# A change to a kernel

A Trainium2 kernel in Tile for eight cores. Each change is traced through the code before it is run; then its result is given, and at the end why.

## The inputs

From the reference program:

~~~python
kernel_name = 'mk_conv_seq_d1_conv_nchw512_r2_6f6ea7'
_drawn_inputs = setup_float32
def setup_float32(seed: int=0):
    np.random.seed(seed)
    _w = jnp.asarray
    def _rec_inputs():
        import jax
        import jax.numpy as jnp
        _gk = jax.random.key(0)
        x = 7.22e-05 + 1 * jax.random.normal(jax.random.fold_in(_gk, 1), (4, 256, 32, 32), jnp.float32)
        return x
    x = _rec_inputs()
    def _L0_conv_setup():
        import jax, jax.numpy as jnp
        import numpy as np
        N_HEADS = 4
        N_GROUPS = 32
        EPS = 1e-05
        def _group_norm(x, w, b):
            bsz, c, h, wd = x.shape
            xg = x.reshape(bsz, N_GROUPS, c // N_GROUPS, h, wd)
            mean = xg.mean(axis=(2, 3, 4), keepdims=True)
            var = xg.var(axis=(2, 3, 4), keepdims=True)
            xg = (xg - mean) * jax.lax.rsqrt(var + EPS)
            x = xg.reshape(bsz, c, h, wd)
            return x * w[None, :, None, None] + b[None, :, None, None]
        def _conv1x1(x, w, b):
            return jnp.einsum('bchw,oc->bohw', x, w) + b[None, :, None, None]
        key = jax.random.key(0)
        ks = jax.random.split(key, 6)
        c = 256
        x = jax.random.normal(ks[0], (4, c, 32, 32), dtype=jnp.float32)
        s = 1.0 / np.sqrt(c)
        wq = jax.random.normal(ks[1], (c, c), dtype=jnp.float32) * s
        wk = jax.random.normal(ks[2], (c, c), dtype=jnp.float32) * s
        wv = jax.random.normal(ks[3], (c, c), dtype=jnp.float32) * s
        wp = jax.random.normal(ks[4], (c, c), dtype=jnp.float32) * s
        zeros = jnp.zeros((c,), dtype=jnp.float32)
        return {'x': x, 'gn_w': jnp.ones((c,), dtype=jnp.float32), 'gn_b': zeros, 'wq': wq, 'bq': zeros, 'wk': wk, 'bk': zeros, 'wv': wv, 'bv': zeros, 'wp': wp, 'bp': zeros}
    _L0_conv_all = _L0_conv_setup()
    _L0_conv_in = {k: v for k, v in _L0_conv_all.items() if k in ('gn_w', 'gn_b', 'wq', 'bq', 'wk', 'bk', 'wv', 'bv', 'wp', 'bp')}
    del _L0_conv_all
    return {'x': x, 'L0_conv_gn_w': _L0_conv_in['gn_w'], 'L0_conv_gn_b': _L0_conv_in['gn_b'], 'L0_conv_wq': _L0_conv_in['wq'], 'L0_conv_bq': _L0_conv_in['bq'], 'L0_conv_wk': _L0_conv_in['wk'], 'L0_conv_bk': _L0_conv_in['bk'], 'L0_conv_wv': _L0_conv_in['wv'], 'L0_conv_bv': _L0_conv_in['bv'], 'L0_conv_wp': _L0_conv_in['wp'], 'L0_conv_bp': _L0_conv_in['bp']}
def setup_float32(seed=0):
    import zlib
    import numpy as np
    out = dict(_drawn_inputs(seed))
    spreads = {'L0_conv_gn_w': (1.0, 0.2),
     'L0_conv_gn_b': (0.0, 0.1),
     'L0_conv_bq': (0.0, 0.8),
     'L0_conv_bk': (0.0, 0.8),
     'L0_conv_bv': (0.0, 0.1),
     'L0_conv_bp': (0.0, 0.1)}
    factors = {}
    for name, (base, spread) in spreads.items():
        noise = np.random.default_rng([zlib.crc32(name.encode()), seed]).standard_normal(out[name].shape)
        drawn = base * np.exp(spread * noise) if base else spread * noise
        out[name] = jnp.asarray(drawn.astype(out[name].dtype))
    for name, factor in factors.items():
        out[name] = (out[name] * factor).astype(out[name].dtype)
    return out
def setup_inputs():
    return {k: jnp.asarray(v).astype(jnp.bfloat16) for k, v in setup_float32(0).items()}
~~~

## The kernel

This version passes the check below.

~~~python
import concourse.bass as bass
import concourse.mybir as mybir
from concourse.libnrt import PhysicalAddress, get_dma_mask_from_physical, logical_to_physical_core_id
BF = mybir.dt.bfloat16
F32 = mybir.dt.float32
AF = mybir.ActivationFunctionType
ALU = mybir.AluOpType
ET = mybir.EngineType
C = 256
T = 1024
NB = 4
EPS = 1e-5
def input_shard_spec():
    return {
        "x": (("core_a", "core_b"), None, None, None),
        "L0_conv_wq": ("hbm", None),
        "L0_conv_wk": ("hbm", None),
        "L0_conv_wv": ("hbm", None),
        "L0_conv_bq": ("hbm",),
        "L0_conv_bk": ("hbm",),
        "L0_conv_bv": ("hbm",),
    }
def kernel(tc, ins, outs):
    nc = tc.nc
    x = ins["x"][:, :, :, :].rearrange("b (ct p) h w -> (b ct) p (h w)", p=128)
    out_v = outs[0][:, :, :, :].rearrange("b (ct p) h w -> p (b ct) (h w)", p=128)
    from contextlib import ExitStack
    with ExitStack() as st:
        cp = st.enter_context(tc.tile_pool(name="cp", bufs=1))
        pp = st.enter_context(tc.tile_pool(name="pp", bufs=4))
        sp = st.enter_context(tc.tile_pool(name="spsum", bufs=3, space=bass.MemoryType.PSUM))
        mp = st.enter_context(tc.tile_pool(name="mpsum", bufs=2, space=bass.MemoryType.PSUM))
        pieces = [(i, 0, 2) for i in range(NB - 1)] + [(NB - 1, 0, 1), (NB - 1, 1, 2)]
        recv = [cp.tile([128, 4, c1 - c0, 256], BF, name=f"recv{i}_{c0}") for i, c0, c1 in pieces]
        arecv = cp.tile([128, NB, 128], BF, name="arecv")
        cc = st.enter_context(
            tc.collective(replica_groups=[list(range(8))], shared_outs=[arecv[:]] + [r[:] for r in recv], sems=2 + NB)
        )
        st.enter_context(tc.manual_schedule(engines={ET.PE, ET.Activation, ET.DVE}))
        mine = nc.tensor.partition_id() % 2
        theirs = 1 - mine
        xt = cp.tile([128, 2, T], BF, name="xt")
        vrow = cp.tile([6, 128], BF, name="vrow")
        vrow2 = cp.tile([3, 128], BF, name="vrow2")
        wn = {n: cp.tile([128, C], BF, name=n + "_n") for n in ("wq", "wk", "wv")}
        wpn = cp.tile([128, 2, C], BF, name="wp_n")
        def ld_x(eng, ct, hh):
            eng.dma_start(out=xt[:, ct, hh * 512 : hh * 512 + 512], in_=x[ct][:, hh * 512 : hh * 512 + 512])
        def ld_w(eng, n):
            eng.dma_start(out=wn[n][:], in_=ins["L0_conv_" + n][:, :])
        def ld_v(eng, n, r, k):
            eng.dma_start(out=vrow[r : r + k, :], in_=ins["L0_conv_" + n][:].rearrange("(k p) -> k p", p=128))
        def ld_v2(eng, n, r, k):
            eng.dma_start(out=vrow2[r : r + k, :], in_=ins["L0_conv_" + n][:].rearrange("(k p) -> k p", p=128))
        nc.scalar.preload_act_table(AF.Sqrt)
        ld_x(nc.sync, 0, 0)
        ld_x(nc.scalar, 0, 1)
        ld_x(nc.sync, 1, 0)
        ld_x(nc.scalar, 1, 1)
        ld_w(nc.sync, "wk")
        ld_w(nc.sync, "wq")
        ld_w(nc.sync, "wv")
        ld_v(nc.sync, "bq", 4, 1)
        ld_v(nc.sync, "bk", 5, 1)
        nc.sync.dma_start(out=wpn[:], in_=ins["L0_conv_wp"][:, :].rearrange("(ot p) c -> p ot c", p=128))
        warm = cp.tile([128, 512], BF, name="warm")
        ident = cp.tile([128, 128], BF, name="ident")
        nc.vector.memset(ident[:], 1.0)
        gmat = cp.tile([128, 128], F32, name="gmat")
        nc.vector.memset(gmat[:], 0.125)
        nc.vector.memset(warm[:], 0.0)
        epsc = cp.tile([128, 1], F32, name="epsc")
        nc.vector.memset(epsc[:], EPS)
        nc.gpsimd.affine_select(out=ident[:], in_=ident[:], compare_op=ALU.is_equal, fill=0.0, base=0, pattern=[[-1, 128]], channel_multiplier=1)
        g3 = gmat[:].rearrange("p (g e) -> p g e", e=8)
        nc.gpsimd.affine_select(out=g3, in_=g3, compare_op=ALU.is_ge, fill=0.0, base=0, pattern=[[-8, 16], [0, 8]], channel_multiplier=1)
        nc.gpsimd.affine_select(out=g3, in_=g3, compare_op=ALU.is_ge, fill=0.0, base=7, pattern=[[8, 16], [0, 8]], channel_multiplier=-1)
        ld_v(nc.gpsimd, "gn_w", 0, 2)
        ld_v(nc.gpsimd, "gn_b", 2, 2)
        ld_v2(nc.gpsimd, "bv", 0, 1)
        ld_v2(nc.gpsimd, "bp", 1, 2)
        v_sb = cp.tile([128, 8, 2, 65], BF, name="v_sb")
        nc.gpsimd.memset(v_sb[:, :, :, 64:65], 1.0)
        wps = mp.tile([128, 512], F32, name="m")
        def spin(n, cols, off=0):
            for _ in range(n):
                nc.tensor.matmul(wps[:, 0:cols], lhsT=warm[:, 0:128], rhs=warm[:, 0:cols], start=True, stop=True)
        for off in (mine, theirs):
            nc.tensor.matmul(wps[:, 0:128], lhsT=warm[:, 0:128], rhs=warm[:, bass.ds(off * 128, 128)], start=True, stop=True)
        spin(5, 512)
        st6 = cp.tile([128, 3, 6], F32, name="st6")
        mv = cp.tile([128, 2, 2], F32, name="mv")
        s2 = cp.tile([128, 2], F32, name="s2")
        sm = cp.tile([128, 2, 2], F32, name="sm")
        junk = cp.tile([128, 2, 512], BF, name="junk")
        def second_moment(out, ct):
            nc.vector.scalar_tensor_tensor(out=out, in0=mv[:, ct, 0:1], scalar=mv[:, ct, 0:1], in1=mv[:, ct, 1:2], op0=ALU.mult, op1=ALU.add)
        nc.vector.bn_stats(out=st6[:, 0, :], in_=xt[:, 0, 0:512])
        nc.vector.bn_aggr(out=mv[:, 0, :], in_=st6[:, 0, :])
        nc.scalar.activation(junk[:, 0, :], xt[:, 0, 512:1024], AF.Copy, scale=1.0 / 1024, accum_out=s2[:, 0:1])
        nc.scalar.activation(junk[:, 1, :], xt[:, 0, 512:1024], AF.Square, scale=1024.0**-0.5, accum_out=s2[:, 1:2])
        nc.vector.bn_stats(out=st6[:, 1, :], in_=xt[:, 1, 0:512])
        nc.vector.bn_stats(out=st6[:, 2, :], in_=xt[:, 1, 512:1024])
        second_moment(mv[:, 0, 1:2], 0)
        nc.vector.bn_aggr(out=mv[:, 1, :], in_=st6[:, 1:3, :].rearrange("p a b -> p (a b)"))
        nc.vector.scalar_tensor_tensor(out=sm[:, 0, :], in0=mv[:, 0, :], scalar=0.5, in1=s2[:], op0=ALU.mult, op1=ALU.add)
        second_moment(sm[:, 1, 1:2], 1)
        nc.vector.tensor_copy(sm[:, 1, 0:1], mv[:, 1, 0:1])
        gps = mp.tile([128, 2, 2], F32, name="m")
        wT = sp.tile([128, 2, 3, 128], BF, name="s")
        for w, n in enumerate(("wk", "wq", "wv")):
            for ct in range(2):
                nc.tensor.transpose(wT[:, ct, w, :], wn[n][:, ct * 128 : ct * 128 + 128], ident[:])
        spin(1, 256)
        nc.tensor.matmul(gps[:].rearrange("p a b -> p (a b)"), lhsT=gmat[:], rhs=sm[:].rearrange("p a b -> p (a b)"), start=True, stop=True)
        vps = sp.tile([128, 6], BF, name="s")
        nc.tensor.transpose(vps[:], vrow[:], ident[0:6, 0:6])
        wr = cp.tile([128, 2, 3, 128], BF, name="wr")
        wt = cp.tile([128, 2, 3, 128], BF, name="wt")
        nvar = cp.tile([128, 2], F32, name="nvar")
        std = cp.tile([128, 2], F32, name="std")
        rstd = cp.tile([128, 2], F32, name="rstd")
        xn = cp.tile([128, 2, T], BF, name="xn")
        vcol = cp.tile([128, 6], F32, name="vcol")
        vcol2 = cp.tile([128, 3], F32, name="vcol2")
        gbb = cp.tile([128, 2], BF, name="gbb")
        def centre(ct, hh):
            sl = slice(hh * 512, hh * 512 + 512)
            nc.vector.tensor_scalar(out=xn[:, ct, sl], in0=xt[:, ct, sl], scalar1=gps[:, ct, 0:1], scalar2=None, op0=ALU.subtract)
        for ct in range(2):
            nc.vector.tensor_scalar(out=nvar[:, ct : ct + 1], in0=gps[:, ct, 0:1], scalar1=gps[:, ct, 0:1], scalar2=gps[:, ct, 1:2], op0=ALU.mult, op1=ALU.subtract)
        nc.scalar.copy(wr[:], wT[:])
        nc.scalar.activation(std[:], nvar[:], AF.Sqrt, scale=-1.0, bias=epsc[:])
        nc.scalar.copy(vcol[:], vps[:])
        nc.scalar.copy(gbb[:], vps[:, 2:4])
        nc.scalar.preload_act_table(AF.Exp)
        centre(0, 0)
        centre(1, 0)
        nc.vector.reciprocal(rstd[:], std[:])
        def scale_w(eng, ct, lo, hi):
            eng.tensor_scalar(out=wt[:, ct, lo:hi, :], in0=wr[:, ct, lo:hi, :], scalar1=rstd[:, ct : ct + 1], scalar2=vcol[:, ct : ct + 1], op0=ALU.mult, op1=ALU.mult)
        scale_w(nc.vector, 0, 0, 2)
        scale_w(nc.vector, 1, 0, 2)
        spin(20, 128)
        bps = mp.tile([128, 3], F32, name="m")
        for k, w in enumerate((1, 0, 2)):
            for ct in range(2):
                nc.tensor.matmul(bps[:, k : k + 1], lhsT=wr[:, ct, w, :], rhs=gbb[:, ct : ct + 1], start=(k == 0 and ct == 0), stop=(k == 2 and ct == 1), skip_group_check=True)
        bias = cp.tile([128, 3], F32, name="bias")
        nc.vector.tensor_tensor(out=bias[:, 0:2], in0=bps[:, 0:2], in1=vcol[:, 4:6], op=ALU.add)
        centre(0, 1)
        centre(1, 1)
        for ct in range(2):
            scale_w(nc.gpsimd, ct, 2, 3)
        k_sb = cp.tile([128, T], BF, name="k_sb")
        q_sb = cp.tile([128, 8, 128], BF, name="q_sb")
        def mm_k(ps, hh):
            for ct in range(2):
                nc.tensor.matmul(ps, lhsT=wt[:, ct, 0, :], rhs=xn[:, ct, hh * 512 : hh * 512 + 512], start=(ct == 0), stop=(ct == 1))
        def mm_q(ps, i0, n, which):
            for ct in range(2):
                xv = xn[:, ct, :].rearrange("p (i r) -> p i r", r=256)
                nc.tensor.matmul(ps, lhsT=wt[:, ct, 1, :], rhs=xv[:, i0 : i0 + n, bass.ds(which * 128, 128)], start=(ct == 0), stop=(ct == 1))
        def ev_q(ps, b0, n):
            nc.vector.tensor_scalar(out=q_sb[:, b0 : b0 + n, :], in0=ps, scalar1=bias[:, 0:1], scalar2=None, op0=ALU.add)
        def mm_v(ps, t0):
            for t in range(4):
                for ct in range(2):
                    nc.tensor.matmul(ps[:, t, :], lhsT=xn[:, ct, (t0 + t) * 128 : (t0 + t) * 128 + 128], rhs=wt[:, ct, 2, :], start=(ct == 0), stop=(ct == 1))
        def ev_v(ps, t0):
            nc.vector.tensor_copy(v_sb[:, t0 : t0 + 4, :, 0:64], ps[:].rearrange("p t (h d) -> p t h d", d=64))
        s_t = {}
        e_t = {}
        av_t = {}
        def mm_s(n):
            b, g = n // 2, n % 2
            s = s_t[n] = sp.tile([128, 2, 4, 128], F32, name="s")
            for t4 in range(4):
                t = 4 * g + t4
                for j in range(2):
                    nc.tensor.matmul(s[:, j, t4, :], lhsT=k_sb[64 * j : 64 * j + 64, t * 128 : t * 128 + 128], rhs=q_sb[64 * j : 64 * j + 64, b, :], start=True, stop=True)
        def do_exp(n):
            e = e_t[n] = pp.tile([128, 2, 4, 128], BF, name="e")
            if n == 15:
                for lo, hi in ((0, 3), (3, 4)):
                    nc.scalar.activation(e[:, :, lo:hi], s_t[n][:, :, lo:hi], AF.Exp, scale=0.125)
            else:
                nc.scalar.activation(e[:], s_t[n][:], AF.Exp, scale=0.125)
        bank = {}
        def mm_av(n):
            b, g = n // 2, n % 2
            if g == 0:
                bank[b] = mp.tile([128, 512], F32, name="m") if b < 7 else sp.tile([128, 512], F32, name="s")
            av = bank[b][:, 0:130].rearrange("p (j d) -> p j d", d=65)
            for t4 in range(4):
                for j in range(2):
                    nc.tensor.matmul(
                        av[:, j, :],
                        lhsT=e_t[n][:, j, t4, :],
                        rhs=v_sb[:, 4 * g + t4, j, :],
                        start=(g == 0 and t4 == 0 and j == 0),
                        stop=(g == 1 and t4 == 3 and j == 1),
                        skip_group_check=True,
                    )
        a_t = {}
        atp = cp.tile([128, NB, 128], BF, name="atp")
        ato = cp.tile([128, NB, 128], BF, name="ato")
        def norm(b):
            av = bank[b][:, 0:130].rearrange("p (j d) -> p j d", d=65)
            r = pp.tile([128, 2], F32, name="r")
            nc.vector.reciprocal(r[:], av[:, :, 64])
            a_t[b] = pp.tile([128, 2, 64], BF, name="a")
            nc.vector.tensor_tensor(out=a_t[b][:], in0=av[:, :, 0:64], in1=r[:].unsqueeze(2).to_broadcast([128, 2, 64]), op=ALU.mult)
        def transp(b):
            tps = bank[b][:, 128:256]
            nc.tensor.matmul(tps, lhsT=a_t[b][:].rearrange("p h d -> p (h d)"), rhs=ident[:], start=True, stop=True)
            dst = atp if b < NB else ato
            nc.vector.tensor_scalar(out=dst[:, b % NB, :], in0=tps, scalar1=bias[:, 2:3], scalar2=None, op0=ALU.add)
        wpt = cp.tile([128, 2, 2, 128], BF, name="wpt")
        def wp_turn():
            ps = mp.tile([128, 4, 128], BF, name="m")
            for k, off in enumerate((mine, theirs)):
                for ot in range(2):
                    nc.tensor.transpose(ps[:, 2 * k + ot, :], wpn[:, ot, bass.ds(off * 128, 128)], ident[:])
            nc.vector.tensor_copy(wpt[:].rearrange("p a b c -> p (a b) c"), ps[:])
        def proj(i):
            b = NB + i
            if i == NB - 1:
                other = sp.tile([128, 2, 4, 128], F32, name="s")
                ops = [bank[b][:, 256:384], other[:, 0, 0, :]]
            else:
                ops = [bank[b][:, 256:384], bank[b][:, 384:512]]
            for k in range(3):
                for ot in range(2):
                    if k == 0:
                        xv = xt[:, ot, i * 256 : i * 256 + 256]
                        lhsT, rhs = ident[:], xv[:, bass.ds(mine * 128, 128)]
                    elif k == 1:
                        lhsT, rhs = wpt[:, 1, ot, :], arecv[:, i, :]
                    else:
                        lhsT, rhs = wpt[:, 0, ot, :], ato[:, i, :]
                    first = k == 0 and (ot == 0 or i == NB - 1)
                    nc.tensor.matmul(ops[ot], lhsT=lhsT, rhs=rhs, start=first, stop=(k == 2), skip_group_check=True)
            if i < NB - 2:
                nc.vector.tensor_tensor(out=recv[i][:, 0, :, 0:128], in0=bank[b][:, 256:512].rearrange("p (o q) -> p o q", o=2), in1=vcol2[:, 1:3].unsqueeze(2).to_broadcast([128, 2, 128]), op=ALU.add)
            elif i == NB - 2:
                for ot in range(2):
                    nc.scalar.activation(recv[i][:, 0, ot, 0:128], ops[ot], AF.Identity, bias=vcol2[:, 1 + ot : 2 + ot])
            else:
                nc.scalar.activation(recv[i][:, 0, 0, 0:128], ops[0], AF.Identity, bias=vcol2[:, 1:2])
                nc.vector.tensor_scalar(out=recv[i + 1][:, 0, 0, 0:128], in0=ops[1], scalar1=vcol2[:, 2:3], scalar2=None, op0=ALU.add)
        def late_vectors():
            vps2 = mp.tile([128, 3], BF, name="m")
            nc.tensor.transpose(vps2[:], vrow2[:], ident[0:3, 0:3])
            nc.vector.tensor_copy(vcol2[:], vps2[:])
            nc.vector.tensor_tensor(out=bias[:, 2:3], in0=bps[:, 2:3], in1=vcol2[:, 0:1], op=ALU.add)
        pb = sp.tile([128, 2, 512], F32, name="s")
        pc = sp.tile([128, 2, 512], F32, name="s")
        q01 = mp.tile([128, 2, 128], F32, name="m")
        mm_k(pb[:, 0, :], 0)
        nc.scalar.activation(k_sb[:, 0:512], pb[:, 0, :], AF.Identity, bias=bias[:, 1:2])
        mm_q(q01[:], 0, 2, theirs)
        ev_q(q01[:], 0, 2)
        mm_k(pc[:, 0, :], 1)
        nc.vector.tensor_scalar(out=k_sb[:, 512:1024], in0=pc[:, 0, :], scalar1=bias[:, 1:2], scalar2=None, op0=ALU.add)
        mm_s(0)
        do_exp(0)
        late_vectors()
        va = mp.tile([128, 4, 128], F32, name="m")
        mm_s(1)
        do_exp(1)
        mm_s(2)
        mm_v(va, 0)
        ev_v(va, 0)
        vb = mp.tile([128, 4, 128], F32, name="m")
        mm_v(vb, 4)
        ev_v(vb, 4)
        q23 = mp.tile([128, 2, 128], F32, name="m")
        mm_q(q23[:], 2, 2, theirs)
        ev_q(q23[:], 2, 2)
        for b in range(2 * NB):
            for n in (2 * b + 3, 2 * b + 4):
                if n < 16:
                    mm_s(n)
            for n in (2 * b + 2, 2 * b + 3):
                if n < 16:
                    do_exp(n)
            if 0 < b < 7:
                transp(b - 1)
            if b == NB:
                for arm in tc.SwitchCoreId([ET.Pool, ET.SP], n=128):
                    rank = arm.logical % 8
                    phys = logical_to_physical_core_id(arm.logical - rank + (rank ^ 1))
                    dst = PhysicalAddress.from_phys(phys)
                    mask = get_dma_mask_from_physical(int(arm) % 128, phys)
                    back = get_dma_mask_from_physical(phys, int(arm) % 128)
                    cc.remote_dma(arecv[:], atp[:], remote_sem=cc.sems[0], pid=dst.pnc, routing_id=dst.rid, dma_engine_mask=mask)
                    cc.wait_inc(cc.sems[0], bin(back).count("1"), acquire=[arecv[:]])
            if b == 7:
                mm_av(14)
                transp(6)
                mm_av(15)
                norm(7)
                proj(NB - 2)
                break
            mm_av(2 * b)
            mm_av(2 * b + 1)
            norm(b)
            if b == 1:
                qo = mp.tile([128, 512], F32, name="m")
                mm_q(qo[:], 0, 4, mine)
                ev_q(qo[:], 4, 4)
            if b == 3:
                wp_turn()
            if b >= NB + 1:
                proj(b - 1 - NB)
        transp(2 * NB - 1)
        proj(NB - 1)
        for arm in tc.SwitchCoreId([ET.Pool, ET.SP], n=128):
            rank = arm.logical % 8
            bt, h = rank // 2, rank % 2
            if rank:
                phys = logical_to_physical_core_id(arm.logical - rank)
                dst = PhysicalAddress.from_phys(phys)
                mask = get_dma_mask_from_physical(int(arm) % 128, phys)
                for k, (i, c0, c1) in enumerate(pieces):
                    for c in range(c1 - c0):
                        cc.remote_dma(recv[k][:, bt, c, h * 128 : h * 128 + 128], recv[k][:, 0, c, 0:128], remote_sem=cc.sems[1 + k], pid=dst.pnc, routing_id=dst.rid, dma_engine_mask=mask)
            else:
                total = 0
                for r_ in range(1, 8):
                    m = get_dma_mask_from_physical(logical_to_physical_core_id(arm.logical + r_), int(arm) % 128)
                    total += bin(m).count("1")
                for k, (i, c0, c1) in enumerate(pieces):
                    cc.wait_inc(cc.sems[1 + k], total * (c1 - c0), acquire=[recv[k][:]])
                    ov = out_v[:, :, i * 256 : i * 256 + 256].rearrange("p (b c) t -> p b c t", c=2)
                    nc.sync.dma_start(out=ov[:, :, c0:c1, :], in_=recv[k][:])
~~~

## The check

Each version is built for the chip and then run in the instruction-level simulator with its race detector on. The run must end, and the outputs must be finite and agree with the reference within bounds. A version can fail by a data race, a semaphore race, a deadlock, NaN or inf, wrong values, a read of memory that it has not written, or a refusal by the build. The simulator fills memory that was never written with NaN and refuses most reads of bytes that still belong to an earlier tile. Tile gives a tile its slot at its first write; tiles of one tag take their slots in the order in which the code first writes them, while other ready work may be reordered; a deadlock over slots is found when the kernel is built.

## Change 1, to the kernel above

~~~diff
--- before.py
+++ after.py
@@ -9,6 +9,7 @@
 C = 256
 T = 1024
 NB = 4
+ORDER = [("p", 0), ("p", 1), ("p", 2), ("o", 0), ("p", 3), ("o", 1), ("o", 2), ("o", 3)]
 EPS = 1e-5
 def input_shard_spec():
     return {
@@ -32,9 +33,9 @@
         mp = st.enter_context(tc.tile_pool(name="mpsum", bufs=2, space=bass.MemoryType.PSUM))
         pieces = [(i, 0, 2) for i in range(NB - 1)] + [(NB - 1, 0, 1), (NB - 1, 1, 2)]
         recv = [cp.tile([128, 4, c1 - c0, 256], BF, name=f"recv{i}_{c0}") for i, c0, c1 in pieces]
-        arecv = cp.tile([128, NB, 128], BF, name="arecv")
+        arecv = [cp.tile([128, 2, 128], BF, name=f"arecv{k}") for k in range(2)]
         cc = st.enter_context(
-            tc.collective(replica_groups=[list(range(8))], shared_outs=[arecv[:]] + [r[:] for r in recv], sems=2 + NB)
+            tc.collective(replica_groups=[list(range(8))], shared_outs=[a[:] for a in arecv] + [r[:] for r in recv], sems=2 + len(pieces))
         )
         st.enter_context(tc.manual_schedule(engines={ET.PE, ET.Activation, ET.DVE}))
         mine = nc.tensor.partition_id() % 2
@@ -174,11 +175,13 @@
         av_t = {}
         def mm_s(n):
             b, g = n // 2, n % 2
+            kind, i = ORDER[b]
+            qb = i + NB * (kind == "o")
             s = s_t[n] = sp.tile([128, 2, 4, 128], F32, name="s")
             for t4 in range(4):
                 t = 4 * g + t4
                 for j in range(2):
-                    nc.tensor.matmul(s[:, j, t4, :], lhsT=k_sb[64 * j : 64 * j + 64, t * 128 : t * 128 + 128], rhs=q_sb[64 * j : 64 * j + 64, b, :], start=True, stop=True)
+                    nc.tensor.matmul(s[:, j, t4, :], lhsT=k_sb[64 * j : 64 * j + 64, t * 128 : t * 128 + 128], rhs=q_sb[64 * j : 64 * j + 64, qb, :], start=True, stop=True)
         def do_exp(n):
             e = e_t[n] = pp.tile([128, 2, 4, 128], BF, name="e")
             if n == 15:
@@ -187,12 +190,12 @@
             else:
                 nc.scalar.activation(e[:], s_t[n][:], AF.Exp, scale=0.125)
         bank = {}
-        def mm_av(n):
+        def mm_av(n, k0=0, k1=4):
             b, g = n // 2, n % 2
-            if g == 0:
+            if b not in bank:
                 bank[b] = mp.tile([128, 512], F32, name="m") if b < 7 else sp.tile([128, 512], F32, name="s")
             av = bank[b][:, 0:130].rearrange("p (j d) -> p j d", d=65)
-            for t4 in range(4):
+            for t4 in range(k0, k1):
                 for j in range(2):
                     nc.tensor.matmul(
                         av[:, j, :],
@@ -214,8 +217,9 @@
         def transp(b):
             tps = bank[b][:, 128:256]
             nc.tensor.matmul(tps, lhsT=a_t[b][:].rearrange("p h d -> p (h d)"), rhs=ident[:], start=True, stop=True)
-            dst = atp if b < NB else ato
-            nc.vector.tensor_scalar(out=dst[:, b % NB, :], in0=tps, scalar1=bias[:, 2:3], scalar2=None, op0=ALU.add)
+            kind, i = ORDER[b]
+            dst = atp if kind == "p" else ato
+            nc.vector.tensor_scalar(out=dst[:, i, :], in0=tps, scalar1=bias[:, 2:3], scalar2=None, op0=ALU.add)
         wpt = cp.tile([128, 2, 2, 128], BF, name="wpt")
         def wp_turn():
             ps = mp.tile([128, 4, 128], BF, name="m")
@@ -224,25 +228,27 @@
                     nc.tensor.transpose(ps[:, 2 * k + ot, :], wpn[:, ot, bass.ds(off * 128, 128)], ident[:])
             nc.vector.tensor_copy(wpt[:].rearrange("p a b c -> p (a b) c"), ps[:])
         def proj(i):
-            b = NB + i
+            b = ORDER.index(("o", i))
             if i == NB - 1:
-                other = sp.tile([128, 2, 4, 128], F32, name="s")
-                ops = [bank[b][:, 256:384], other[:, 0, 0, :]]
+                ops0 = mp.tile([128, 512], F32, name="m")
+                ops1 = sp.tile([128, 512], F32, name="s")
+                ops = [ops0[:, 0:128], ops1[:, 0:128]]
             else:
-                ops = [bank[b][:, 256:384], bank[b][:, 384:512]]
+                t = bank[b] if i < NB - 2 else sp.tile([128, 512], F32, name="s")
+                ops = [t[:, 256:384], t[:, 384:512]]
             for k in range(3):
                 for ot in range(2):
                     if k == 0:
                         xv = xt[:, ot, i * 256 : i * 256 + 256]
                         lhsT, rhs = ident[:], xv[:, bass.ds(mine * 128, 128)]
                     elif k == 1:
-                        lhsT, rhs = wpt[:, 1, ot, :], arecv[:, i, :]
+                        lhsT, rhs = wpt[:, 1, ot, :], arecv[i // 2][:, i % 2, :]
                     else:
                         lhsT, rhs = wpt[:, 0, ot, :], ato[:, i, :]
                     first = k == 0 and (ot == 0 or i == NB - 1)
                     nc.tensor.matmul(ops[ot], lhsT=lhsT, rhs=rhs, start=first, stop=(k == 2), skip_group_check=True)
             if i < NB - 2:
-                nc.vector.tensor_tensor(out=recv[i][:, 0, :, 0:128], in0=bank[b][:, 256:512].rearrange("p (o q) -> p o q", o=2), in1=vcol2[:, 1:3].unsqueeze(2).to_broadcast([128, 2, 128]), op=ALU.add)
+                nc.vector.tensor_tensor(out=recv[i][:, 0, :, 0:128], in0=t[:, 256:512].rearrange("p (o q) -> p o q", o=2), in1=vcol2[:, 1:3].unsqueeze(2).to_broadcast([128, 2, 128]), op=ALU.add)
             elif i == NB - 2:
                 for ot in range(2):
                     nc.scalar.activation(recv[i][:, 0, ot, 0:128], ops[ot], AF.Identity, bias=vcol2[:, 1 + ot : 2 + ot])
@@ -265,57 +271,68 @@
         nc.vector.tensor_scalar(out=k_sb[:, 512:1024], in0=pc[:, 0, :], scalar1=bias[:, 1:2], scalar2=None, op0=ALU.add)
         mm_s(0)
         do_exp(0)
-        late_vectors()
         va = mp.tile([128, 4, 128], F32, name="m")
         mm_s(1)
         do_exp(1)
         mm_s(2)
         mm_v(va, 0)
         ev_v(va, 0)
+        mm_s(3)
         vb = mp.tile([128, 4, 128], F32, name="m")
         mm_v(vb, 4)
         ev_v(vb, 4)
         q23 = mp.tile([128, 2, 128], F32, name="m")
         mm_q(q23[:], 2, 2, theirs)
         ev_q(q23[:], 2, 2)
-        for b in range(2 * NB):
+        def trade(k):
+            for arm in tc.SwitchCoreId([ET.Pool, ET.SP], n=128):
+                rank = arm.logical % 8
+                phys = logical_to_physical_core_id(arm.logical - rank + (rank ^ 1))
+                dst = PhysicalAddress.from_phys(phys)
+                mask = get_dma_mask_from_physical(int(arm) % 128, phys)
+                back = get_dma_mask_from_physical(phys, int(arm) % 128)
+                cc.remote_dma(arecv[k][:], atp[:, 2 * k : 2 * k + 2, :], remote_sem=cc.sems[k], pid=dst.pnc, routing_id=dst.rid, dma_engine_mask=mask)
+                cc.wait_inc(cc.sems[k], bin(back).count("1"), acquire=[arecv[k][:]])
+        for b in range(6):
             for n in (2 * b + 3, 2 * b + 4):
-                if n < 16:
+                if n > 3:
                     mm_s(n)
             for n in (2 * b + 2, 2 * b + 3):
-                if n < 16:
-                    do_exp(n)
-            if 0 < b < 7:
+                do_exp(n)
+            if b:
                 transp(b - 1)
-            if b == NB:
-                for arm in tc.SwitchCoreId([ET.Pool, ET.SP], n=128):
-                    rank = arm.logical % 8
-                    phys = logical_to_physical_core_id(arm.logical - rank + (rank ^ 1))
-                    dst = PhysicalAddress.from_phys(phys)
-                    mask = get_dma_mask_from_physical(int(arm) % 128, phys)
-                    back = get_dma_mask_from_physical(phys, int(arm) % 128)
-                    cc.remote_dma(arecv[:], atp[:], remote_sem=cc.sems[0], pid=dst.pnc, routing_id=dst.rid, dma_engine_mask=mask)
-                    cc.wait_inc(cc.sems[0], bin(back).count("1"), acquire=[arecv[:]])
-            if b == 7:
-                mm_av(14)
-                transp(6)
-                mm_av(15)
-                norm(7)
-                proj(NB - 2)
-                break
+            if b == 2:
+                trade(0)
+            if b == 5:
+                trade(1)
             mm_av(2 * b)
             mm_av(2 * b + 1)
             norm(b)
-            if b == 1:
+            if b == 0:
                 qo = mp.tile([128, 512], F32, name="m")
                 mm_q(qo[:], 0, 4, mine)
                 ev_q(qo[:], 4, 4)
-            if b == 3:
+            if b == 1:
+                late_vectors()
+            if b == 2:
                 wp_turn()
-            if b >= NB + 1:
-                proj(b - 1 - NB)
-        transp(2 * NB - 1)
-        proj(NB - 1)
+            if b == 4:
+                proj(0)
+        mm_s(15)
+        for n in (14, 15):
+            do_exp(n)
+        mm_av(12)
+        transp(5)
+        mm_av(13)
+        norm(6)
+        proj(1)
+        mm_av(14)
+        transp(6)
+        mm_av(15)
+        norm(7)
+        proj(2)
+        transp(7)
+        proj(3)
         for arm in tc.SwitchCoreId([ET.Pool, ET.SP], n=128):
             rank = arm.logical % 8
             bt, h = rank // 2, rank % 2
@@ -325,13 +342,13 @@
                 mask = get_dma_mask_from_physical(int(arm) % 128, phys)
                 for k, (i, c0, c1) in enumerate(pieces):
                     for c in range(c1 - c0):
-                        cc.remote_dma(recv[k][:, bt, c, h * 128 : h * 128 + 128], recv[k][:, 0, c, 0:128], remote_sem=cc.sems[1 + k], pid=dst.pnc, routing_id=dst.rid, dma_engine_mask=mask)
+                        cc.remote_dma(recv[k][:, bt, c, h * 128 : h * 128 + 128], recv[k][:, 0, c, 0:128], remote_sem=cc.sems[2 + k], pid=dst.pnc, routing_id=dst.rid, dma_engine_mask=mask)
             else:
                 total = 0
                 for r_ in range(1, 8):
                     m = get_dma_mask_from_physical(logical_to_physical_core_id(arm.logical + r_), int(arm) % 128)
                     total += bin(m).count("1")
                 for k, (i, c0, c1) in enumerate(pieces):
-                    cc.wait_inc(cc.sems[1 + k], total * (c1 - c0), acquire=[recv[k][:]])
+                    cc.wait_inc(cc.sems[2 + k], total * (c1 - c0), acquire=[recv[k][:]])
                     ov = out_v[:, :, i * 256 : i * 256 + 256].rearrange("p (b c) t -> p b c t", c=2)
                     nc.sync.dma_start(out=ov[:, :, c0:c1, :], in_=recv[k][:])
~~~

### Trace

1. Hunks in order:
- `ORDER` is a new constant: block b to (kind, i).
- `arecv` becomes two tiles [128,2,128]; `sems` becomes 2 + len(pieces) = 7 (was 6).
- `mm_s` indexes `q_sb` by `qb`.
- `mm_av` gains k0, k1 and `if b not in bank`.
- `transp` picks `atp`/`ato` and column i from `ORDER`.
- `proj` uses `ORDER.index`; `proj(2)` takes a new "s" tile; `proj(3)` takes one "m" and one "s" tile.
- `late_vectors()` leaves its place after `do_exp(0)`; `mm_s(3)` is hoisted.
- `trade(k)` replaces the single exchange, called at b == 2 and b == 5.
- The loop runs to 6; `qo` moves from b == 1 to b == 0; `late_vectors()` goes to b == 1; `wp_turn` to b == 2; the tail is unrolled.
- The final gather uses `cc.sems[2 + k]`.

2. `ORDER` and `q_sb`. Blocks 0, 1, 2, 4 are "p" with i = 0..3, so qb = 0..3. Blocks 3, 5, 6, 7 are "o" with i = 0..3, so qb = 4..7. `ev_q(q01, 0, 2)` and `ev_q(q23, 2, 2)` fill 0..3 and `ev_q(qo, 4, 4)` fills 4..7. Block 3 first needs qb = 4 at `mm_s(6)`, issued at b = 1 (n = 5, 6). Is `qo` evaluated by then? It is written in program order at the end of b = 0, so the move of `qo` is logically required and its data dependence closes.

3. Semaphores. `trade` uses sems 0 and 1; the gather uses 2 + k for k = 0..4, so 2..6; seven are declared. Every trade waits on its own semaphore. No shared count is found here.

4. Trade data. At b = 2, `transp(1)` has just filled `atp[:, 1, :]`, so `atp[:, 0:2]` is complete. At b = 5, `transp(4)` fills i = 3, after `transp(2)` at b = 3 filled i = 2. `trade(1)` follows it. `proj(0)` at b = 4 reads `arecv[0]` and `ato[:, 0]`; `transp(3)` runs at b = 4 just before. Those writers precede their readers.

5. "s" slots: three of 4 KiB, two banks each; with "m" two of one bank, 6 + 2 = 8 banks. Early order, after wT and vps: pb, pc, s0, s1, s2, s3. s1 takes pb's place after the k_sb evacuation, s2 pc's, s3 s0's after `do_exp(0)`, which is written earlier. At b = 0 `n > 3` skips the hoisted 3, then `mm_s(4)` takes s1's place after `do_exp(1)`. `do_exp(2)` and `do_exp(3)` follow. No cycle in this tag at the start.

6. "m" slots: two. The tiles in order of first write are now wps, gps, bps, q01, va, vb, q23, bank[0], qo, bank[1], vps2, and so on. What is the last access of each?
- wps: `spin(20, 128)`, before bps is written.
- gps: `centre(1, 1)` on DVE, before q01's matmuls in program order.
- bps: `in0=bps[:, 2:3]` inside `late_vectors`, unchanged by the diff.
- q01, va, vb, q23: each closed by its own `ev_*` right away.
- bank[0]: `tps = bank[b][:, 128:256]` in `transp(0)`, with its DVE read, at b = 1.

In the old text `late_vectors()` ran after `do_exp(0)`, so bps was freed before va was written: q01 was already evacuated, vps2 took its slot, and both went free.

7. Can the new placement run with two slots? wps and gps occupy A and B. bps takes A after `spin(20, 128)`. q01 takes B after `centre(1, 1)`. va, vb and q23 could each reuse B as long as the allocator hands out whichever slot is free. If it rotates strictly, va would already wait for bps. Under the kinder reading, the loop begins with bps in A and B free.

8. Loop b = 0 by hand. `mm_s(4)`, `do_exp(2)`, `do_exp(3)`; no `transp`; `mm_av(0)` first writes bank[0] into B; `mm_av(1)`; `norm(0)`. Then `qo = mp.tile(...)`, `mm_q(qo[:], 0, 4, mine)`. Slot A still belongs to bps, whose last reader is in `late_vectors()` at the end of b = 1. Slot B belongs to bank[0], whose last accessors are in `transp(0)` at b = 1. So three "m" tiles are live with bufs=2.

9. Could another order resolve it? `tc.manual_schedule(engines={ET.PE, ET.Activation, ET.DVE})` holds PE, ACT and DVE to the written order. The first matmul of `qo` on PE waits for a release. The release of B needs the `transp(0)` matmul, which stands behind `qo` on PE. The release of A needs the DVE add in `late_vectors`, which needs `vcol2`, which needs the PE transpose into vps2, also behind `qo`. Even that DVE add itself is behind `ev_q(qo...)`. Both possible releases are behind the waiter, so the cycle closes whichever allocation is used. "m" tiles cannot borrow from the "s" pool, a separate pool with its own tag.

10. A second consequence of moving `late_vectors`. At b = 1, `transp(0)` executes `scalar1=bias[:, 2:3]` into `atp[:, 0, :]`. The only writer of `bias[:, 2:3]` is `late_vectors`, called later in the same trip, after `norm(1)`. Does an earlier writer exist? The early add writes only `bias[:, 0:2]`. So DVE would read a never-written column of `bias`. This needs the run to reach b = 1, after the point in step 8.

11. Remaining places. `vcol2` is first read by `proj(0)` at b = 4, after `late_vectors`, so that closes. `wpt` is written at b = 2, before `proj(0)`. At b = 2, bank[2] and the `wp_turn` tile take the two slots, with bank[1] released by `transp(1)` earlier in the trip. `proj(0)` uses bank[3], because `ORDER.index(("o", 0))` is 3, while bank[4] holds the other slot; bank[3] is freed after `proj(0)`, before bank[5] is written. At the tail bank[6] needs a slot at `mm_av(12)`: bank[4] went at `transp(4)` in b = 5, and bank[5] stays until `proj(1)`. Two live, which fits. `proj(3)` takes an "m" after bank[6]'s `transp(6)`, and an "s" after the exponents; bank[7] and the tile of `proj(2)` hold the other "s" slots, so that fits too.

12. Weighing. Certain on every order that PE and DVE may take is the slot cycle at `qo` in b = 0: bps, bank[0] and `qo` need three "m" slots and two exist. It is met at the build, before any simulated read. The unwritten `bias[:, 2:3]` in `transp(0)` is also certain by program order but lies behind that cycle. The forecast is a deadlock over slots of the "m" tag.

Verdict before the run: it deadlocks (chance of passing: 2 in 100).

### Result

The version deadlocked.

~~~text
concourse.bass_interp.DeadlockException: Deadlock detected!
Tile m_360 (needed by I-361, InstMatmult from kernel.py::164) is waiting for a slot of tag 'm' (without tag= or offset=, a tile's tag is its name) of pool 'mpsum' (bufs=2); all of that tag's slots are held by m_232, m_339.
If the tiles on a line above must be live at the same time, raise bufs= for their tag or give some of them another tag.
Core 0, ins I-362, InstMatmult from kernel.py::164 deadlocked waiting for instruction I-361, InstMatmult from kernel.py::164 to start in instruction I-362
Core 0, ins I-363, InstTensorScalarPtr from kernel.py::166 deadlocked waiting for instruction I-362, InstMatmult from kernel.py::164 to complete in instruction I-363
Core 0, ins I-365, InstMatmult from kernel.py::184 deadlocked waiting for instruction I-362, InstMatmult from kernel.py::164 to start in instruction I-365
Core 0, ins I-366, InstMatmult from kernel.py::184 deadlocked waiting for instruction I-365, InstMatmult from kernel.py::184 to start in instruction I-366
Core 0, ins I-367, InstMatmult from kernel.py::184 deadlocked waiting for instruction I-366, InstMatmult from kernel.py::184 to start in instruction I-367
Core 0, ins I-369, InstMatmult from kernel.py::184 deadlocked waiting for instruction I-368, InstMatmult from concourse/kernels
~~~

## Trying a fix

Steps 8 and 9 found it: m_360 is `qo`, and I-361 and I-362 its matmuls in `mm_q`; the holders m_232 and m_339 are `bps` and `bank[0]`. Step 10's unwritten `bias[:, 2:3]` sits behind it. `late_vectors()` must precede both `mm_av(0)` and `transp(0)`.

~~~diff
--- before.py
+++ after.py
@@ -302,4 +302,6 @@
             if b:
                 transp(b - 1)
+            else:
+                late_vectors()
             if b == 2:
                 trade(0)
@@ -313,6 +315,4 @@
                 mm_q(qo[:], 0, 4, mine)
                 ev_q(qo[:], 4, 4)
-            if b == 1:
-                late_vectors()
             if b == 2:
                 wp_turn()
~~~

At b = 0 `vps2` takes the slot that `q23` left; the add then frees `bps`, so `bank[0]` and `qo` have both slots. `transp(0)` frees `bank[0]` before `bank[1]`, and finds `bias[:, 2:3]` written. Later "m" and "s" tiles again fit by count. The risk left is what the deadlock hid: two trades on separate semaphores and the unrolled tail, neither simulated yet. Both trace as closed, so passing is likely. Chance of passing: 88 in 100.

The patched version passed the check.

The run confirms that both slots suffice with `late_vectors()` in trip 0, and that the two trades and the unrolled tail, until then hidden, hold in the simulator; the patched version was not run on a chip. The patch cures the fault. It gives up only the move of `late_vectors()` past `qo`, to the end of trip 1. Directly after `ev_q(q23[:], 2, 2)` the printed order would also close.

## Why change 1 failed

The rule is that two slots must serve all live tiles of the tag; it comes from the message and `bufs=2`. A manual order turns a shortage into a cycle when each release stands behind the waiter on an ordered engine, or needs work that stands behind it there. Before the change, `late_vectors()` stood ahead of `va`, so the last read of `bps` came before `bank[0]` and `qo` needed slots.

The same place protected `bias[:, 2:3]`: a value must be written before its first reader in program order, here `transp(0)`.

On a chip. The build stops while the instructions are being ordered, so no program exists and nothing reaches a chip.

The trace in hindsight. Steps 6 to 9 decided it. The message confirms the waiting tile, the tag and two holders.

Step 11 has one slip: `vcol2` is first read inside `late_vectors` itself, by the add that takes `vcol2[:, 0:1]`, and not by `proj(0)`. That read follows its writer, so the step's conclusion stands.

Step 10's second fault, `transp(0)` reading `bias[:, 2:3]` before its only writer, follows from the printed order but was not run. The patched version does not have it, because `late_vectors()` now runs in trip 0, before `transp(0)` in trip 1. Step 7's doubt over slot rotation did not matter.

To carry over. When a block is moved later in a kernel with a manually ordered schedule, find the pool tiles whose last read or write lies inside it, and count them, at each point up to and through its new place, with the other tiles of the same tag that are still live there, those that the block itself takes included. Check also that values it writes are not read earlier.
